# Layer-normalised cross-attention with residual, then a layer-normalised e4m3-quantised linear layer

A Trainium2 kernel in raw Bass, and a series of changes to it. Each change is traced through the code, then its result is given.

Each engine runs its own program, and semaphores alone order the programs against each other. Set-up splits the scaled `Wq` and `Wout`, keys and values into high and low fp16 parts. For each of eight batches the tensor engine builds pieces of `m_buf` and `n_buf` in `ps_x` and `ps_p`; the scalar engine stores each high part and the vector engine the remainder, which frees the slot. For each of 64 row tiles, `step` turns normalised rows, forms scores, takes a softmax, applies `n_buf` and stores the residual sum to DRAM. A last phase reloads those tiles, rounds them to e4m3 steps, multiplies by the rounded weight and adds the product, with tiles of alternating parity in double buffers.

## The inputs

The reference program's inputs, by name, type and shape:

~~~text
x: float32 [8, 1024, 1024]
ctx_512: float32 [8, 64, 256]
L0_xattn_Wq: float32 [1024, 1024]
L0_xattn_Wkv_expand: float32 [2048, 256]
L0_xattn_Wout: float32 [1024, 1024]
L0_ffn_weight: bfloat16 [1024, 1024]
~~~

## The kernel

This version passes the check below. Parts that the changes do not touch are left out, as marked.

~~~python
from contextlib import ExitStack
import concourse.bass as bass
from concourse import mybir
F32 = mybir.dt.float32
F16 = mybir.dt.float16
BF16 = mybir.dt.bfloat16
U32 = mybir.dt.uint32
ALU = mybir.AluOpType
ACT = mybir.ActivationFunctionType
AX = mybir.AxisListType
ROWS_MAX = bass.bass_isa.ReduceOp.max
P = 128
HD = 64
LN_EPS = 1e-5
E4M3_MAX = 448.0
AMAX_TO = 2.0 ** 13
M_SCALE = 2.0 ** -20
N_SCALE = 2.0 ** -14
XN_SCALE = 2.0 ** 10
P_SCALE = 2.0 ** 14
AMAX_FLOOR = 2.0 ** -40
ROUND_SHIFT = 2.0 ** 20
ROUND_LEAST = 1.5 * 2.0 ** 14
EXPONENT_BITS = 0x7F800000
HALF_BIT = 0x00400000
MASKED = -3.0e38
def xattn_ffn_kernel(nc, x, ctx, Wq, Wkv, Wout, Wffn, out):
    B, S, H = x.shape
    SK, L = ctx.shape[1:]
    NH = H // HD
    NP = NH // 2
    CT = H // P
    LT = L // P
    TB = S // P
    T = B * TB
    KEYS = B * SK
    HALF = 512
# ... lines 38 to 40 left out
    with ExitStack() as scope:
        def sb(name, shape, dt):
            return scope.enter_context(nc.sbuf_tensor(name, shape, dt))
        def sem(name):
            return scope.enter_context(nc.semaphore(name))
        x1_dram = nc.dram_tensor("x1_scratch", [T * P, H], F32, kind="Internal").ap()
        kv_dram = nc.dram_tensor("kv_scratch", [2, P, 2 * NP, KEYS], F16, kind="Internal").ap()
# ... lines 48 to 93 left out
        quant_a = sb("quant_a", [P, T], F32)
        quant_b = sb("quant_b", [P, T], F32)
        quant_a20, quant_b20 = ident[:, 0:T], ident[:, T:2 * T]
        ps_s = scope.enter_context(nc.psum_tensor("ps_s", [P, H], F32))
        ps_o = scope.enter_context(nc.psum_tensor("ps_o", [P, H], F32))
        ps_x = scope.enter_context(nc.psum_tensor("ps_x", [P, H], F32))
        ps_p = scope.enter_context(nc.psum_tensor("ps_p", [P, H], F32))
        def flat(t):
            return t[:].rearrange("p a b c -> p (a b c)")
        wq_f = flat(m_buf).bitcast(F32).rearrange("p (j c) -> p j c", c=H)
        wout_f = flat(n_buf).bitcast(F32).rearrange("p (a c) -> p a c", c=H)
        wkv_f = tile_space[:, 8:12, :].rearrange("p a (b l) -> p (a b) l", l=L)
        ctx_f = tile_space[:, 12, :].rearrange("p (a l) -> p a l", l=L)
        wkv_t = tile_space[:, 4:8, :].rearrange("p (a q) r -> p a (q r)", a=LT)
        ctx_t = tile_space[:, 3, :].rearrange("p (a k) -> p a k", a=LT)
        k_f = wo_t[:, 0].rearrange("p j c -> p (j c)").bitcast(F32).rearrange("p (j k) -> p j k", k=KEYS)
        v_f = w8_raw[:].rearrange("p j c -> p (j c)").bitcast(F32).rearrange("p (j k) -> p j k", k=KEYS)
        k_hi_t, k_lo_t = (tile_space[:, i:i + 2, :].rearrange("p a c -> p (a c)").bitcast(F16)
                          .rearrange("p (j k) -> p j k", k=KEYS) for i in (8, 10))
        v_hi_t, v_lo_t = (flat(n_buf)[:, i:i + 4096].rearrange("p (j k) -> p j k", k=KEYS) for i in (0, 4096))
        wq_nat_hi = wo_t[:, 0]
        wq_nat_lo = (tile_space[:, 4:8, :].rearrange("p a c -> p (a c)").bitcast(F16)
                     .rearrange("p (j c) -> p j c", c=H))
        NG = 2 * NP
        EVEN, ODD = slice(0, HD), slice(HD, P)
        def wq_heads(e):
            return wq_stack[:].rearrange("p (j e) c -> p e j c", e=2)[:, e]
        const_made = sem("const_made")
        diag_zeroed = sem("diag_zeroed")
        got_ctx = sem("got_ctx")
        got_wkv = [sem(f"got_wkv{q}") for q in range(4)]
# ... lines 125 to 204 left out
        w8_q = [wq_flat[:, 8192 + i * H:8192 + (i + 1) * H].bitcast(BF16) for i in range(2)]
        w8_t = wo_t[:, 0].bitcast(BF16)
        w8_ps = ps_p[:, 0:HALF].bitcast(BF16)
        X2 = 8
        x2 = [tile_space[:, i, :] for i in range(X2)]
        flat_n = flat(n_buf)
        v_t, u_t, g_t, a_t = ([flat_n[:, i * 2048:(i + 1) * 2048].bitcast(F32) for i in (k, k + 1)] for k in (0, 2, 4, 6))
        r_t = [tile_space[:, 10, :].bitcast(BF16)[:, i * H:(i + 1) * H] for i in (0, 1)]
        rt_t = [tile_space[:, 11, :].bitcast(BF16)[:, i * H:(i + 1) * H] for i in (0, 1)]
        y_t = [tile_space[:, 12, :].bitcast(BF16)[:, i * H:(i + 1) * H] for i in (0, 1)]
        r_ps = [ps_x[:, 0:HALF].bitcast(BF16), ps_p[:, 0:HALF].bitcast(BF16)]
        y_ps = [ps_s, ps_o]
        slots0 = [ps_s, ps_o, ps_x, ps_p]
        USES_CTX, USES_WKV, USES_KV = 1, 4, NG // 2
        USES0 = USES_CTX + USES_WKV + USES_KV
        def is_step(tt, n):
            return isinstance(tt, int) and tt == n
        QUAD = CT // 2
        def extra(b, tt):
            if not isinstance(tt, int):
                return QUAD
            return QUAD * ((tt > 0) + (tt > TB - 2 and not is_step(b, B - 1)))
        def x_uses(b, tt):
            return b * (TB + CT) + tt + (QUAD + 2 + extra(b, tt))
        def p_uses(b, tt):
            return b * (TB + CT) + tt + (QUAD + extra(b, tt))
        PASSES = ((0, 0), (0, 1), (1, 0))
        block = scope.enter_context(nc.Block())
        def batch(eng, b, step, unroll=False):
            step(b, 0, 0, b * TB)
            if unroll:
                for tt in range(1, 5):
                    step(b, tt, tt % 2, b * TB + tt)
            else:
                with eng.Fori(0, 2) as j:
                    step(b, 2 * j + 1, 1, b * TB + 2 * j + 1)
                    step(b, 2 * j + 2, 0, b * TB + 2 * j + 2)
            for tt in range(5, TB):
                step(b, tt, tt % 2, b * TB + tt)
        @block.sync
        def _(sp):
            sp.dma_start(ctx_f, ctx.rearrange("b k l -> (b k) l").rearrange("(a p) l -> p a l", p=P)).then_inc(got_ctx, 16)
            wkv_rows = Wkv.rearrange("(a p) l -> p a l", p=P)
            for q in range(4):
                sp.dma_start(wkv_f[:, 4 * q:4 * q + 4, :], wkv_rows[:, 4 * q:4 * q + 4, :]).then_inc(got_wkv[q], 16)
            wq_rows = Wq.rearrange("(j p) c -> p j c", p=P)
            wout_rows = Wout.rearrange("(a p) c -> p a c", p=P)
            for i in range(2):
                half = slice(4 * i, 4 * i + 4)
                sp.dma_start(wq_f[:, half, :], wq_rows[:, half, :]).then_inc(got_wq[i], 16)
            for i in range(2):
                half = slice(4 * i, 4 * i + 4)
                sp.dma_start(wout_f[:, half, :], wout_rows[:, half, :]).then_inc(got_wout[i], 16)
            def load_x(to, got, t, e):
                sp.dma_start(to[e], x_rows[bass.ds(t * P, P), :]).then_inc(got[e], 16)
# ... lines 260 to 262 left out
            def load_k(of):
                for to, swap in ((k_hilo, 0), (k_lohi, 1)):
                    for s, rows in enumerate((EVEN, ODD)):
                        for e in range(2):
                            sp.dma_start(to[rows].rearrange("d (j e) k -> d e j k", e=2)[:, e],
                                         of(s ^ swap, e)).then_inc(got_k, 16)
            def load_v(of):
                for s in range(2):
                    for rows in (EVEN, ODD):
                        sp.dma_start(v_diag[rows, s, :, rows], of(s, rows)).then_inc(got_v, 16)
            sp.wait_ge(k_split, 1)
            load_k(lambda s, e: (k_hi_t, k_lo_t)[s][(EVEN, ODD)[e], :, 0:SK])
            for i in range(4):
                sp.wait_ge(wq_split, i + 1)
                pairs = slice(2 * i, 2 * i + 2)
                for src, even_to, odd_to in ((wq_nat_hi, EVEN, ODD), (wq_nat_lo, ODD, EVEN)):
                    sp.dma_start(wq_heads(0)[even_to, pairs, :], src[EVEN, pairs, :]).then_inc(wq_moved, 16)
                    sp.dma_start(wq_heads(1)[odd_to, pairs, :], src[ODD, pairs, :]).then_inc(wq_moved, 16)
            for s, src in enumerate((k_hi_t, k_lo_t)):
                sp.dma_start(kv_dram[s, :, 0:NP, :], src).then_inc(kv_stored, 16)
            sp.wait_ge(diag_zeroed, 1)
            sp.wait_ge(v_split, 1)
            load_v(lambda s, rows: (v_hi_t, v_lo_t)[s][rows, :, 0:SK])
            for s, src in enumerate((v_hi_t, v_lo_t)):
                sp.dma_start(kv_dram[s, :, NP:NG, :], src).then_inc(kv_stored, 16)
            sp.dma_start(w8_raw[:], Wffn.rearrange("(a p) c -> p a c", p=P)).then_inc(got_w8, 16)
            for t in range(2, 4):
                sp.wait_ge(xn_ready, t - 1)
                load_x(xa, got_xa, t, t % 2)
            def next_kv(b):
                sp.wait_ge(p_full, p_uses(b - 1, 0))
                if isinstance(b, int):
                    sp.wait_ge(kv_stored, 64)
                load_k(lambda s, e: kv_dram[s, (EVEN, ODD)[e], 0:NP, bass.ds(b * SK, SK)])
                sp.wait_ge(p_full, p_uses(b - 1, 1))
                load_v(lambda s, rows: kv_dram[s, rows, NP:NG, bass.ds(b * SK, SK)])
            def step(b, tt, e, t):
                known = isinstance(t, int)
                if not known or t + 4 < T:
                    sp.wait_ge(xn_ready, t + 3)
                    load_x(xa, got_xa, t + 4, e)
                if not (known and t == 0):
                    sp.wait_ge(x1_ready, t + 1)
                if not known or t + 1 < T:
                    load_x(xr, got_xr, t + 1, 1 - e)
                if not (known and t == 0):
                    sp.dma_start(x1_dram[bass.ds((t - 1) * P, P), :], x1[1 - e]).then_inc(x1_stored[1 - e], 16)
                if is_step(tt, 0) and not (known and t >= T - TB):
                    next_kv(b + 1)
# ... lines 312 to 317 left out
            def load_x1(t, i):
                sp.dma_start(x2[i], x1_dram[bass.ds(t * P, P), :]).then_inc(got_x1[i], 16)
# ... lines 320 to 326 left out
            def store_out(t, i):
                sp.wait_ge(sum_ready, t + 1)
                sp.dma_start(out_rows[bass.ds(t * P, P), :], x2[i]).then_inc(out_stored[i], 16)
# ... lines 330 to 338 left out
            for i in range(X2):
                sp.wait_ge(out_stored[i], 16 * (T // X2))
            sp.wait_ge(kv_stored, 64)
        @block.gpsimd
        def _(pool):
            nc.gpsimd.memset(ident[:], 0.0).then_inc(const_made, 1)
            nc.gpsimd.memset(causal[:], 0.0).then_inc(const_made, 1)
            nc.gpsimd.memset(minus_half[:], -0.5).then_inc(const_made, 1)
            pool.wait_ge(const_made, 3)
            nc.gpsimd.affine_select(out=ident[:], in_=ident[:], compare_op=ALU.not_equal, fill=1.0, base=0,
                                    pattern=[[-1, P]], channel_multiplier=1).then_inc(const_made, 1)
            nc.gpsimd.affine_select(out=causal[:], in_=causal[:], compare_op=ALU.is_ge, fill=MASKED, base=0,
                                    pattern=[[-1, SK]], channel_multiplier=1).then_inc(const_made, 1)
            pool.wait_ge(const_made, 5)
            nc.gpsimd.tensor_copy(ident_bf[:], ident[:]).then_inc(const_made, 1)
            nc.gpsimd.memset(flat(v_diag), 0.0).then_inc(diag_zeroed, 1)
            pool.wait_ge(amax_rows, 1)
            nc.gpsimd.partition_all_reduce(amax4_all[:, 0:2], amax4[:, 0:2], P, ROWS_MAX).then_inc(amax_done, 1)
            def inverse_deviation(t, e):
                pool.wait_ge(var_ready, t + 1)
                nc.gpsimd.tensor_tensor(rstd[e][:], veps[e][:], minus_half[:, 0:1], ALU.pow).then_inc(rstd_ready, 1)
            inverse_deviation(0, 0)
            inverse_deviation(1, 1)
            pool.wait_ge(amax_rows, 2)
            nc.gpsimd.partition_all_reduce(amax4_all[:, 2:4], amax4[:, 2:4], P, ROWS_MAX).then_inc(amax_done, 1)
            with pool.Fori(1, TB // 2) as j:
                inverse_deviation(2 * j, 0)
                inverse_deviation(2 * j + 1, 1)
            pool.wait_ge(w_amax_rows, 1)
            nc.gpsimd.partition_all_reduce(small[:, 1:2], small[:, 0:1], P, ROWS_MAX).then_inc(w_amax_done, 1)
            with pool.Fori(TB // 2, T // 2) as j:
                inverse_deviation(2 * j, 0)
                inverse_deviation(2 * j + 1, 1)
            old, new = slice(0, T - TB), slice(T - TB, T)
            pool.wait_ge(var1_ready, 1)
            nc.gpsimd.tensor_tensor(rstd1[:, old], var1[:, old], minus_half[:, old], ALU.pow).then_inc(rstd1_ready, 1)
            pool.wait_ge(var1_ready, 2)
            nc.gpsimd.tensor_tensor(rstd1[:, new], var1[:, new], minus_half[:, new], ALU.pow).then_inc(rstd1_ready, 1)
            pool.wait_ge(x_amax_rows, 1)
            nc.gpsimd.partition_all_reduce(small[:, 3:4], small[:, 2:3], P, ROWS_MAX).then_inc(x_amax_done, 1)
            with pool.Fori(0, T // X2) as q:
                for i in range(X2):
                    pool.wait_ge(y_ready, q * X2 + i + 1)
                    nc.gpsimd.tensor_tensor(x2[i], x2[i], y_t[i % 2], ALU.add).then_inc(sum_ready, 1)
        @block.tensor
        def _(pe):
            use = [0]
            def next_slot():
                n = use[0]
                use[0] += 1
                if n >= 4:
                    pe.wait_ge(turned_read, n - 3)
                return slots0[n % 4]
# ... lines 392 to 449 left out
            def turn(to, tile, full, by=ident):
                for c in range(CT):
                    mm = nc.tensor.transpose(to[:, c * P:(c + 1) * P], tile[:, c * P:(c + 1) * P], by[:])
                mm.then_inc(full, 1)
            def turn_w8(a):
                pe.wait_ge(w8_ready, a + 1)
                turn(w8_ps, w8_q[a % 2], w8_full, ident_bf)
            def step(b, tt, e, t):
                known = isinstance(t, int)
                last = known and t >= T - TB
                xb, pb = x_uses(b, tt), p_uses(b, tt)
                if last and tt >= 2:
                    pe.wait_ge(w8_read, tt - 1)
                pe.wait_ge(p_ready, t + 1)
                pe.wait_ge(p_free, pb)
                turn(ps_p, pr, p_full)
                n_here = is_step(tt, 0)
                if n_here:
                    pe.wait_ge(got_v, 64 * b + 64)
                if not known or t + 1 < T:
                    pe.wait_ge(x_free, xb)
                    pe.wait_ge(s_read, t + 1)
                    split_product(ps_s, xt_buf, m_buf, s_full,
                                  (lambda c: make_n(c, (xb, pb + 1)[c % 2] + c // 2)) if n_here else None)
                if not known or t + 2 < T:
                    pe.wait_ge(xn_ready, t + 3)
                    if n_here:
                        pe.wait_ge(x_free, xb + QUAD)
                    turn(ps_x, xn[e], x_full)
                pe.wait_ge(p_free, pb + 1 + QUAD * n_here)
                if last and tt >= 1:
                    turn_w8(tt - 1)
                pe.wait_ge(x1_ready, t + 1)
                if is_step(tt, TB - 2) and not last:
                    pe.wait_ge(got_k, 128 * b + 256)
                    split_product(ps_o, pt_buf, n_buf, o_full, lambda c: make_m(c, (xb + 1, pb + 1)[c % 2] + c // 2))
                else:
                    split_product(ps_o, pt_buf, n_buf, o_full)
            pe.wait_ge(turned_read, USES0)
            pe.wait_ge(got_k, 128)
            pe.wait_ge(wq_moved, 16 * 16)
            for j in range(NP):
                make_m(j, j // 2)
                if j == 0:
                    pe.wait_ge(wout_sum, CT)
                if j >= 2:
                    pe.wait_ge(wt_free, j - 1)
# ... lines 497 to 499 left out
                mm.then_inc(wt_full, 1)
            pe.wait_ge(x_free, QUAD)
            pe.wait_ge(xn_ready, 1)
            turn(ps_x, xn[0], x_full)
            pe.wait_ge(wt_free, NP)
            pe.wait_ge(p_free, QUAD)
            pe.wait_ge(x_free, QUAD + 1)
            split_product(ps_s, xt_buf, m_buf, s_full)
            pe.wait_ge(xn_ready, 2)
# ... lines 509 to 511 left out
            batch(pe, B - 1, step, unroll=True)
            pe.wait_ge(w8_read, CT - 1)
            turn_w8(CT - 1)
            def turn_r(t, e, first):
                pe.wait_ge(r_ready, t + 1)
                if not first:
                    pe.wait_ge(rt_ready, t - 1)
                turn(r_ps[e], r_t[e], r_full, ident_bf)
            def linear(t, e, first):
                pe.wait_ge(rt_ready, t + 1)
                if not first:
                    pe.wait_ge(y_ready, t - 1)
                for c in range(CT):
                    for half in range(2):
                        cols = slice(half * HALF, (half + 1) * HALF)
                        mm = nc.tensor.matmul(y_ps[e][:, cols], rt_t[e][:, c * P:(c + 1) * P], w8_t[:, c, cols],
                                              start=(c == 0), stop=(c == CT - 1))
                mm.then_inc(y_full, 1)
            pe.wait_ge(w8_read, CT)
            pe.wait_ge(x1_ready, T + 1)
            turn_r(0, 0, True)
# ... lines 533 to 545 left out
        def _(act):
            def copy_out(n, to):
                act.wait_ge(turned, n + 1)
                nc.scalar.activation(to, slots0[n % 4][:].rearrange("p (a k) -> p a k", a=2), ACT.Copy).then_inc(turned_read, 1)
            copy_out(0, ctx_t)
            for q in range(4):
                copy_out(1 + q, wkv_t[:, :, q * HALF:(q + 1) * HALF])
            for g2 in range(USES_KV):
                if g2 == 6:
                    act.wait_ge(scales_made, 1)
                    for i in range(2):
                        part = slice(4 * i, 4 * i + 4)
# ... lines 558 to 560 left out
                copy_out(USES_CTX + USES_WKV + g2, kv_to[:, 2 * (g2 % 4):2 * (g2 % 4) + 2, :])
            act.wait_ge(k_split, 1)
            for i in range(4):
                pairs = slice(2 * i, 2 * i + 2)
                nc.scalar.activation(wq_nat_hi[:, pairs, :], wq_f[:, pairs, :], ACT.Copy,
                                     scale=to_f16[:, 0:1]).then_inc(wq_hi, 1)
            for a in range(CT):
                if a % 4 == 0:
                    act.wait_ge(got_wout[a // 4], 16)
                if a > 0:
                    act.wait_ge(wout_sum, a)
                nc.scalar.activation(ps_o[:], wout_f[:, a, :], ACT.Abs, accum_out=wout_sums[:, a:a + 1]).then_inc(wout_sum, 1)
            def take_hi(to, slot, full, n, scale, done):
                act.wait_ge(full, n)
                nc.scalar.activation(to, slot[:], ACT.Copy, scale=scale).then_inc(done, 1)
            def take_mn(to, c, n, scale):
                slot, full, done = ((ps_x, x_full, x_hi), (ps_p, p_full, p_hi))[c % 2]
                take_hi(to[:, 0, c, :], slot, full, n + 1, scale, done)
            def exponentials(t):
                act.wait_ge(s_read, t + 1)
                nc.scalar.activation(ex, sub, ACT.Exp, scale=score_scale[:]).then_inc(exp_done, 1)
            def deviations(t, e):
                act.wait_ge(mean_ready, t + 1)
                nc.scalar.activation(dev, x1[e], ACT.Abs, bias=neg_mean[e][:]).then_inc(dev_ready, 1)
            def quotients(a):
                if a == 0:
                    act.wait_ge(w_scale_made, 1)
                else:
                    act.wait_ge(w8_ready, a)
                nc.scalar.activation(w_tmp[0], w8_raw[:, a, :], ACT.Copy, scale=small[:, 5:6]).then_inc(w_quot, 1)
            def copy_w8(a):
                act.wait_ge(w8_full, a + 1)
                nc.scalar.activation(w8_t[:, :, a * P:(a + 1) * P], w8_ps.rearrange("p (c o) -> p c o", c=CT),
                                     ACT.Copy).then_inc(w8_read, 1)
            def step(b, tt, e, t):
                known = isinstance(t, int)
                last = known and t >= T - TB
                xb, pb = x_uses(b, tt), p_uses(b, tt)
                take_hi(pt_buf[:, 0, :], ps_p, p_full, pb + 1, P_SCALE, p_hi)
                grown = 0
                grow_n = lambda c: take_mn(n_buf, c, (xb, pb + 1)[c % 2] + c // 2, N_SCALE)
                if is_step(tt, 0):
                    grown = QUAD
                    if known and t == 0:
                        act.wait_ge(kv_stored, 64)
                    grow_n(0)
                    grow_n(1)
                if not (known and t == 0):
                    deviations(t - 1, 1 - e)
                if last:
                    quotients(tt)
                if is_step(tt, 0):
                    for c in range(2, CT):
                        grow_n(c)
                if not known or t + 2 < T:
                    take_hi(xt_buf[:, 0, :], ps_x, x_full, xb + grown + 1, XN_SCALE, x_hi)
                if last and tt >= 1:
                    copy_w8(tt - 1)
                if not known or t + 1 < T:
                    exponentials(t + 1)
                if is_step(tt, TB - 2) and not last:
                    for c in range(CT):
                        take_mn(m_buf, c, (xb + 1, pb + 1)[c % 2] + c // 2, M_SCALE)
            def take_wout(j):
                act.wait_ge(wt_full, j + 1)
                nc.scalar.activation(wo_t[:, 0, j, :], (ps_s, ps_o)[j % 2][:], ACT.Copy, scale=to_f16[:, 2:3]).then_inc(wt_hi, 1)
            act.wait_ge(wq_moved, 16 * 16)
            take_mn(m_buf, 0, 0, M_SCALE)
            take_mn(m_buf, 1, 0, M_SCALE)
            act.wait_ge(scales_made, 2)
            for j in range(NP):
                take_wout(j)
                if j + 2 < NP:
                    take_mn(m_buf, j + 2, (j + 2) // 2, M_SCALE)
            act.wait_ge(kv_stored, 32)
            take_hi(xt_buf[:, 0, :], ps_x, x_full, QUAD + 1, XN_SCALE, x_hi)
            nc.scalar.activation(v_hi_t, v_f, ACT.Copy, scale=to_f16[:, 3:4]).then_inc(v_hi, 1)
# ... lines 638 to 644 left out
            deviations(T - 1, 1)
            def values(t, i, e, first):
                act.wait_ge(got_x1[i], (t - i) * (16 // X2) + 16)
                if not first:
                    act.wait_ge(g_done, t - 1)
                nc.scalar.activation(u_t[e], x2[i], ACT.Identity, bias=quant_b20[:, bass.ds(t, 1)],
                                     scale=quant_a20[:, bass.ds(t, 1)]).then_inc(u_ready, 1)
                if e == 0:
                    if not first:
                        act.wait_ge(a_done, t - 1)
                    nc.scalar.activation(v_t[e], x2[i], ACT.Identity, bias=quant_b[:, bass.ds(t, 1)],
                                         scale=quant_a[:, bass.ds(t, 1)]).then_inc(v_ready, 1)
            def copy_rt(t, e, first):
                act.wait_ge(r_full, t + 1)
                if not first:
                    act.wait_ge(y_full, t - 1)
                nc.scalar.activation(rt_t[e], r_ps[e], ACT.Copy).then_inc(rt_ready, 1)
            def scaled(t, e, first):
                act.wait_ge(y_full, t + 1)
                if not first:
                    act.wait_ge(sum_ready, t - 1)
                nc.scalar.activation(y_t[e], y_ps[e][:], ACT.Copy, scale=small[:, 8:9]).then_inc(y_ready, 1)
            act.wait_ge(quant_ready, 1)
            for t in range(3):
                values(t, t, t % 2, t < 2)
            for t in range(2):
                copy_rt(t, t, True)
                values(t + 3, t + 3, (t + 3) % 2, False)
            def step2(t, i, first=False):
                e, ahead = i % 2, (i + 5) % X2
                scaled(t, e, first)
                copy_rt(t + 2, e, False)
                values(t + 5, ahead, ahead % 2, False)
            for t in range(3):
                step2(t, t, t < 2)
            with act.Fori(0, T // X2 - 1) as q:
                for i in range(3, 3 + X2):
                    step2(q * X2 + i, i % X2)
            for t in range(T - 5, T):
                scaled(t, t % 2, False)
                if t + 2 < T:
                    copy_rt(t + 2, t % 2, False)
        @block.vector
        def _(dve):
            steps = [0]
            def then(ins):
                steps[0] += 1
                ins.then_inc(dve_step, 1)
                dve.wait_ge(dve_step, steps[0])
            for i in range(2):
                dve.wait_ge(got_wq[i], 16)
                nc.vector.tensor_reduce(small[:, 4 + i:5 + i], wq_f[:, 4 * i:4 * i + 4, :], AX.XY, ALU.max,
                                        apply_absolute_value=True).then_inc(dve_step, 1)
            dve.wait_ge(turned_read, USES_CTX + USES_WKV + 4)
            nc.vector.tensor_reduce(amax4[:, 1:2], k_f, AX.XY, ALU.max, apply_absolute_value=True).then_inc(dve_step, 1)
            steps[0] = 3
            dve.wait_ge(dve_step, steps[0])
            nc.vector.tensor_tensor(amax4[:, 0:1], small[:, 4:5], small[:, 5:6], ALU.max).then_inc(amax_rows, 1)
            def powers(cols, done):
                dve.wait_ge(amax_done, done)
                then(nc.vector.tensor_scalar(amax4_all[:, cols], amax4_all[:, cols], AMAX_FLOOR, None, ALU.max))
                then(nc.vector.tensor_scalar(amax4_all[:, cols].bitcast(U32), amax4_all[:, cols].bitcast(U32),
                                             EXPONENT_BITS, None, ALU.bitwise_and))
                then(nc.vector.tensor_scalar(from_f16[:, cols], amax4_all[:, cols], 1.0 / AMAX_TO, None, ALU.mult))
                then(nc.vector.reciprocal(to_f16[:, cols], from_f16[:, cols]))
            powers(slice(0, 2), 1)
            nc.vector.tensor_scalar(score_scale[:], from_f16[:, 0:1], from_f16[:, 1:2],
                                    1.0 / (M_SCALE * XN_SCALE * HD ** 0.5), ALU.mult, ALU.mult).then_inc(scales_made, 1)
            for i in range(2):
                part = slice(4 * i, 4 * i + 4)
                dve.wait_ge(k_hi, i + 1)
                lo = nc.vector.scalar_tensor_tensor(out=k_lo_t[:, part, :], in0=k_f[:, part, :], scalar=to_f16[:, 1:2],
                                                    in1=k_hi_t[:, part, :], op0=ALU.mult, op1=ALU.subtract)
                lo.then_inc((dve_step, k_split)[i], 1)
            steps[0] += 1
            dve.wait_ge(turned_read, USES0)
# ... lines 721 to 727 left out
            def take_lo(to, hi, slot, n, scale, hi_done, free):
                dve.wait_ge(hi_done, n)
                nc.vector.scalar_tensor_tensor(out=to, in0=slot[:], scalar=scale, in1=hi, op0=ALU.mult,
                                               op1=ALU.subtract).then_inc(free, 1)
            def take_mn(to, c, n, scale):
                slot, done, free = ((ps_x, x_hi, x_free), (ps_p, p_hi, p_free))[c % 2]
                take_lo(to[:, 1, c, :], to[:, 0, c, :], slot, n + 1, scale, done, free)
            def variance(t, e):
                dve.wait_ge(got_xa[e], (t - e) * 8 + 16)
                for half in range(2):
                    nc.vector.bn_stats(stats_a[:, half, :], xa[e][:, half * HALF:(half + 1) * HALF]).then_inc(a_stats, 1)
                dve.wait_ge(a_stats, 2 * t + 2)
                nc.vector.memset(wait_carrier[:], 0.0)
                nc.vector.bn_aggr(mv_a[e][:], stats_a[:].rearrange("p a b -> p (a b)")).then_inc(a_aggr, 1)
                dve.wait_ge(a_aggr, t + 1)
                nc.vector.tensor_scalar(veps[e][:], mv_a[e][:, 1:2], LN_EPS, None, ALU.add).then_inc(var_ready, 1)
            def normalise(t, e):
                dve.wait_ge(rstd_ready, t + 1)
                nc.vector.tensor_scalar(xn[e], xa[e], mv_a[e][:, 0:1], rstd[e][:], ALU.subtract,
                                        ALU.mult).then_inc(xn_ready, 1)
            def heads(ap):
                return ap.rearrange("p (h k) -> p h k", h=NH)
            def across(ap):
                return ap.unsqueeze(2).to_broadcast([P, NH, SK])
            def mask_scores(t):
                dve.wait_ge(s_full, t + 1)
                nc.vector.tensor_tensor(heads(ps_s[:]), heads(ps_s[:]),
                                        causal[:].unsqueeze(1).to_broadcast([P, NH, SK]), ALU.add).then_inc(masked, 1)
            def maxima(t, masks=None):
                if masks is None:
                    dve.wait_ge(s_full, t + 1)
                else:
                    dve.wait_ge(masked, masks)
                nc.vector.tensor_reduce(hmax[:], heads(ps_s[:]), AX.X, ALU.max).then_inc(max_done, 1)
                dve.wait_ge(max_done, t + 1)
                nc.vector.tensor_tensor(heads(sub), heads(ps_s[:]), across(hmax[:]), ALU.subtract).then_inc(s_read, 1)
            def probabilities(t):
                dve.wait_ge(exp_done, t + 1)
                nc.vector.tensor_reduce(hsum[:], heads(ex), AX.X, ALU.add).then_inc(sum_done, 1)
                dve.wait_ge(sum_done, t + 1)
                nc.vector.reciprocal(hinv[:], hsum[:]).then_inc(inv_done, 1)
                dve.wait_ge(inv_done, t + 1)
                nc.vector.tensor_tensor(heads(pr), heads(ex), across(hinv[:]), ALU.mult).then_inc(p_ready, 1)
            def residual(t, e, stored=True):
                dve.wait_ge(o_full, t + 1)
                dve.wait_ge(got_xr[e], (t - e) * 8 + 16)
# ... lines 774 to 783 left out
                dve.wait_ge(b_aggr, t + 1)
                nc.vector.tensor_scalar(neg_mean[e][:], mv_b[:, 0:1], -1.0, None, ALU.mult).then_inc(mean_ready, 1)
                nc.vector.tensor_copy(mean1[:, bass.ds(t, 1)], mv_b[:, 0:1]).then_inc(kept, 1)
                nc.vector.tensor_scalar(var1[:, bass.ds(t, 1)], mv_b[:, 1:2], LN_EPS, None, ALU.add).then_inc(kept, 1)
            def peak(t):
                dve.wait_ge(dev_ready, t + 1)
                nc.vector.tensor_reduce(peak1[:, bass.ds(t, 1)], dev, AX.X, ALU.max).then_inc(x1_done, 1)
            def round_e4m3(rounded, v, u, g, s):
                then(nc.vector.tensor_scalar(g.bitcast(U32), u.bitcast(U32), EXPONENT_BITS, HALF_BIT,
                                             ALU.bitwise_and, ALU.bitwise_or))
                then(nc.vector.scalar_tensor_tensor(out=s, in0=g, scalar=ROUND_LEAST, in1=v, op0=ALU.max, op1=ALU.add))
                return nc.vector.scalar_tensor_tensor(out=rounded, in0=g, scalar=ROUND_LEAST, in1=s, op0=ALU.max,
                                                      op1=ALU.subtract)
# ... lines 797 to 807 left out
            def step(b, tt, e, t):
                known = isinstance(t, int)
                last = known and t >= T - TB
                xb, pb = x_uses(b, tt), p_uses(b, tt)
                take_lo(pt_buf[:, 1, :], pt_buf[:, 0, :], ps_p, pb + 1, P_SCALE, p_hi, p_free)
                norm = not known or t + 3 < T
                grown = 0
                grow_n = lambda c: take_mn(n_buf, c, (xb, pb + 1)[c % 2] + c // 2, N_SCALE)
                grow_m = lambda c: take_mn(m_buf, c, (xb + 1, pb + 1)[c % 2] + c // 2, M_SCALE)
                if is_step(tt, 0):
                    grown = QUAD
                    grow_n(0)
                if not (known and t == 0):
                    residual(t - 1, 1 - e, stored=not (known and t < 3))
                if is_step(tt, 0):
                    grow_n(1)
                if norm:
                    variance(t + 3, 1 - e)
                if is_step(tt, 0):
                    grow_n(2)
                if not (known and t == 0):
                    peak(t - 1)
                if norm:
                    normalise(t + 3, 1 - e)
                if is_step(tt, 0):
                    for c in range(3, CT):
                        grow_n(c)
                if not known or t + 1 < T:
                    if is_step(tt, TB - 1):
                        mask_scores(t + 1)
                        maxima(t + 1, masks=b + 2)
                    else:
                        maxima(t + 1)
                if not known or t + 2 < T:
                    take_lo(xt_buf[:, 1, :], xt_buf[:, 0, :], ps_x, xb + grown + 1, XN_SCALE, x_hi, x_free)
                grow = is_step(tt, TB - 2) and not last
                if grow:
                    grow_m(0)
                if not known or t + 1 < T:
                    probabilities(t + 1)
                if grow:
                    for c in range(1, CT):
                        grow_m(c)
                if known and t == 3:
                    dve.wait_ge(got_w8, 16)
                    nc.vector.tensor_reduce(small[:, 0:1], w8_raw[:], AX.XY, ALU.max,
                                            apply_absolute_value=True).then_inc(w_amax_rows, 1)
                if known and t == 6:
                    dve.wait_ge(w_amax_done, 1)
                    then(nc.vector.tensor_scalar(small[:, 4:5], small[:, 1:2], 1.0 / E4M3_MAX, 1e-12, ALU.mult, ALU.max))
                    nc.vector.reciprocal(small[:, 5:6], small[:, 4:5]).then_inc(w_scale_made, 1)
                if last:
                    if tt == 1:
                        dve.wait_ge(kept, 2 * (T - TB))
                        nc.vector.tensor_copy(small[:, 15:16], mv_b[:, 0:1]).then_inc(var1_ready, 1)
                    quantise_w8(tt)
            def take_wout(j):
                dve.wait_ge(wt_hi, j + 1)
                nc.vector.scalar_tensor_tensor(out=wo_t[:, 1, j, :], in0=(ps_s, ps_o)[j % 2][:], scalar=to_f16[:, 2:3],
                                               in1=wo_t[:, 0, j, :], op0=ALU.mult, op1=ALU.subtract).then_inc(wt_free, 1)
            variance(0, 0)
            variance(1, 1)
            dve.wait_ge(wq_moved, 16 * 16)
            normalise(0, 0)
            normalise(1, 1)
            take_mn(m_buf, 0, 0, M_SCALE)
            dve.wait_ge(wout_sum, CT)
            nc.vector.tensor_reduce(amax4[:, 2:3], wout_sums[:], AX.X, ALU.add).then_inc(amax_rows, 1)
            take_mn(m_buf, 1, 0, M_SCALE)
            powers(slice(2, 4), 2)
            nc.vector.tensor_scalar(out_scale[:], from_f16[:, 2:3], from_f16[:, 3:4],
                                    1.0 / (N_SCALE * P_SCALE), ALU.mult, ALU.mult).then_inc(scales_made, 1)
            for j in range(NP):
                take_wout(j)
                if j + 2 < NP:
                    take_mn(m_buf, j + 2, (j + 2) // 2, M_SCALE)
            take_lo(xt_buf[:, 1, :], xt_buf[:, 0, :], ps_x, QUAD + 1, XN_SCALE, x_hi, x_free)
            dve.wait_ge(v_hi, 1)
            nc.vector.scalar_tensor_tensor(out=v_lo_t, in0=v_f, scalar=to_f16[:, 3:4], in1=v_hi_t, op0=ALU.mult,
                                           op1=ALU.subtract).then_inc(v_split, 1)
            variance(2, 0)
            mask_scores(0)
            maxima(0, masks=1)
            take_lo(xt_buf[:, 1, :], xt_buf[:, 0, :], ps_x, QUAD + 2, XN_SCALE, x_hi, x_free)
            normalise(2, 0)
            probabilities(0)
            nc.vector.memset(wait_carrier[:], 0.0).then_inc(x1_ready, 1)
            batch(dve, 0, step, unroll=True)
            with dve.Fori(1, B - 1) as b:
                batch(dve, b, step)
            batch(dve, B - 1, step, unroll=True)
            residual(T - 1, 1)
            dve.wait_ge(kept, 2 * T)
            nc.vector.tensor_copy(small[:, 15:16], mv_b[:, 0:1]).then_inc(var1_ready, 1)
            peak(T - 1)
            dve.wait_ge(rstd1_ready, 2)
            dve.wait_ge(x1_done, T)
            then(nc.vector.tensor_tensor(quant_a20, peak1[:], rstd1[:], ALU.mult))
            nc.vector.tensor_reduce(small[:, 2:3], quant_a20, AX.X, ALU.max).then_inc(x_amax_rows, 1)
            dve.wait_ge(x_amax_done, 1)
            then(nc.vector.tensor_scalar(small[:, 6:7], small[:, 3:4], 1.0 / E4M3_MAX, 1e-12, ALU.mult, ALU.max))
            then(nc.vector.reciprocal(small[:, 7:8], small[:, 6:7]))
            then(nc.vector.tensor_scalar(quant_a[:], rstd1[:], small[:, 7:8], None, ALU.mult))
            then(nc.vector.scalar_tensor_tensor(out=quant_b[:], in0=mean1[:], scalar=-1.0, in1=quant_a[:], op0=ALU.mult,
                                                op1=ALU.mult))
            nc.vector.tensor_scalar(small[:, 8:9], small[:, 6:7], small[:, 4:5], None, ALU.mult).then_inc(dve_step, 1)
            nc.vector.tensor_scalar(quant_a20, quant_a[:], ROUND_SHIFT, None, ALU.mult).then_inc(dve_step, 1)
            steps[0] += 2
            dve.wait_ge(dve_step, steps[0])
            nc.vector.tensor_scalar(quant_b20, quant_b[:], ROUND_SHIFT, None, ALU.mult).then_inc(quant_ready, 1)
            def constant_g(t, e, first=False):
                dve.wait_ge(u_ready, t + 1)
                if not first:
                    dve.wait_ge(r_ready, t - 1)
                nc.vector.tensor_scalar(g_t[e].bitcast(U32), u_t[e].bitcast(U32), EXPONENT_BITS, HALF_BIT,
                                        ALU.bitwise_and, ALU.bitwise_or).then_inc(g_done, 1)
            def value_v(t, i, first=False):
                dve.wait_ge(got_x1[i], (t - i) * (16 // X2) + 16)
                if not first:
                    dve.wait_ge(a_done, t - 1)
                nc.vector.tensor_scalar(v_t[1], x2[i], quant_a[:, bass.ds(t, 1)], quant_b[:, bass.ds(t, 1)], ALU.mult,
                                        ALU.add).then_inc(v_odd, 1)
            def rounded(t, e, first=False):
                dve.wait_ge(a_done, t + 1)
                if not first:
                    dve.wait_ge(r_full, t - 1)
                nc.vector.scalar_tensor_tensor(out=r_t[e], in0=g_t[e], scalar=ROUND_LEAST, in1=a_t[e], op0=ALU.max,
                                               op1=ALU.subtract).then_inc(r_ready, 1)
            def two_tiles(base, i, before, last=False):
                t, pairs = base + i, before + i // 2 + 1
                first = isinstance(t, int) and t == 0
# ... lines 939 to 960 left out
_INS = ['x', 'ctx_512', 'L0_xattn_Wq', 'L0_xattn_Wkv_expand', 'L0_xattn_Wout', 'L0_ffn_weight']
_OUTS = [((8, 1024, 1024), 'float32')]
def kernel(**inputs):
# ... lines 964 to 969 left out
    for name in _INS:
        a = _np.ascontiguousarray(inputs[name])
        arrays[f"in_{name}_dram"] = a
        args.append(nc.dram_tensor(f"in_{name}_dram", a.shape, _mybir.dt.from_np(a.dtype), kind="ExternalInput").ap())
    for i, (shape, dtype) in enumerate(_OUTS):
        dt = _mybir.dt.from_np(_np.dtype(dtype))
        args.append(nc.dram_tensor(f"out_{i}_dram", shape, dt, kind="ExternalOutput").ap())
# ... lines 977 to 980 left out
~~~

## The check

Each version is built for the chip and then run in the instruction-level simulator with its race detector on. The run must end, and the outputs must be finite and agree with the reference within bounds. A version can fail by a data race (a PSUM bank conflict among them), a semaphore race, a deadlock, NaN or inf, wrong values, a read of memory that it has not written, or a refusal by the build. The simulator fills memory that was never written with NaN and refuses most reads of bytes that still belong to an earlier tile.

## Change 1, to the kernel above

~~~diff
--- before.py
+++ after.py
@@ -217,17 +217,15 @@
         slots0 = [ps_s, ps_o, ps_x, ps_p]
         USES_CTX, USES_WKV, USES_KV = 1, 4, NG // 2
         USES0 = USES_CTX + USES_WKV + USES_KV
-        def is_step(tt, n):
-            return isinstance(tt, int) and tt == n
         QUAD = CT // 2
-        def extra(b, tt):
+        def extra(tt):
             if not isinstance(tt, int):
                 return QUAD
-            return QUAD * ((tt > 0) + (tt > TB - 2 and not is_step(b, B - 1)))
+            return QUAD * ((tt > 0) + (tt > TB - 2))
         def x_uses(b, tt):
-            return b * (TB + CT) + tt + (QUAD + 2 + extra(b, tt))
+            return b * (TB + CT) + tt + (QUAD + 2 + extra(tt))
         def p_uses(b, tt):
-            return b * (TB + CT) + tt + (QUAD + extra(b, tt))
+            return b * (TB + CT) + tt + (QUAD + extra(tt))
         PASSES = ((0, 0), (0, 1), (1, 0))
         block = scope.enter_context(nc.Block())
         def batch(eng, b, step, unroll=False):
@@ -241,6 +239,8 @@
                     step(b, 2 * j + 2, 0, b * TB + 2 * j + 2)
             for tt in range(5, TB):
                 step(b, tt, tt % 2, b * TB + tt)
+        def is_step(tt, n):
+            return isinstance(tt, int) and tt == n
         @block.sync
         def _(sp):
             sp.dma_start(ctx_f, ctx.rearrange("b k l -> (b k) l").rearrange("(a p) l -> p a l", p=P)).then_inc(got_ctx, 16)
@@ -665,22 +665,28 @@
                     act.wait_ge(sum_ready, t - 1)
                 nc.scalar.activation(y_t[e], y_ps[e][:], ACT.Copy, scale=small[:, 8:9]).then_inc(y_ready, 1)
             act.wait_ge(quant_ready, 1)
-            for t in range(3):
-                values(t, t, t % 2, t < 2)
-            for t in range(2):
-                copy_rt(t, t, True)
-                values(t + 3, t + 3, (t + 3) % 2, False)
-            def step2(t, i, first=False):
-                e, ahead = i % 2, (i + 5) % X2
-                scaled(t, e, first)
-                copy_rt(t + 2, e, False)
-                values(t + 5, ahead, ahead % 2, False)
-            for t in range(3):
-                step2(t, t, t < 2)
+            values(0, 0, 0, True)
+            values(1, 1, 1, True)
+            copy_rt(0, 0, True)
+            values(2, 2, 0, False)
+            copy_rt(1, 1, True)
+            values(3, 3, 1, False)
+            scaled(0, 0, True)
+            copy_rt(2, 0, False)
+            values(4, 4, 0, False)
+            scaled(1, 1, True)
+            copy_rt(3, 1, False)
+            values(5, 5, 1, False)
+            def step2(t, i):
+                scaled(t, i % 2, False)
+                copy_rt(t + 2, i % 2, False)
+                values(t + 4, (i + 4) % X2, i % 2, False)
+            for t in range(2, 4):
+                step2(t, t)
             with act.Fori(0, T // X2 - 1) as q:
-                for i in range(3, 3 + X2):
-                    step2(q * X2 + i, i % X2)
-            for t in range(T - 5, T):
+                for i in range(X2):
+                    step2(q * X2 + 4 + i, (4 + i) % X2)
+            for t in range(T - 4, T):
                 scaled(t, t % 2, False)
                 if t + 2 < T:
                     copy_rt(t + 2, t % 2, False)
~~~

The change drops the last-batch exception from `extra`, moves `is_step` below `batch`, and has the scalar engine run `values` four tiles ahead instead of five. Two things are to be checked: whether `x_uses` and `p_uses` equal the uses made of `ps_x` and `ps_p` at every step of batch `B - 1`, and whether the new `values` order leaves every wait reachable.

`B`, `TB` and `CT` are 8 and `QUAD` is 4. `p_free` rises 4 times in set-up for the odd pieces of `m_buf`, then 16 times in each of batches 0 to 6: eight turns of `pr`, four odd pieces of `n_buf`, four of `m_buf`. In batch 7 `not last` excludes `m_buf`. Before its step 7 the count is 4 + 112 + 7 + 4 = 127. There `QUAD * ((tt > 0) + (tt > TB - 2))` is 8, so `p_uses(7, 7)` is 112 + 7 + 12 = 131.

`pe.wait_ge(p_free, pb)` therefore asks for 131 against 127. The next rise of `p_free` is the vector engine's `take_lo` for `pt_buf`, which waits for `p_hi` 132. The scalar engine's `take_hi` waits for `p_full` 132, and `p_full` rises next by `turn(ps_p, pr, p_full)`, queued behind the tensor engine's own wait. The circle is closed.

`is_step` is defined before any engine body calls it. The reordered `values` calls stand behind `act.wait_ge(quant_ready, 1)`, after every step, so they are not reached.

Verdict: it deadlocks.

Result: the version deadlocked.

~~~text
DeadlockException: Deadlock detected!
simulate(): machine quiescent with 32 timeline(s) still parked — deadlock:
  core 0 I-3374: parked on DeviceAcquire { device: Engine { engine: PE, component: WAIT_STAGE }, role: OTHER, parts: DeviceParts { mask: 65535, mode: 0 } }
  core 0 I-3374: parked on SemWait { wait: SyncWait { sync_type: semaphore, id: 143, ant_name: Some("p_free"), wait_mode: sem_ge_imm, wait_value: Some(131), wait_reg: None }, receive_overhead_ns: 29 }
  core 0 I-3375: parked on DeviceAcquire { device: Engine { engine: PE, component: WAIT_STAGE }, role: OTHER, parts: DeviceParts { mask: 65535, mode: 0 } }
  core 0 I-3376: parked on DeviceAcquire { device: Engine { engine: PE, component: WAIT_STAGE }, role: OTHER, parts: DeviceParts { mask: 65535, mode: 0 } }
[cut]
~~~

## Change 2, to the kernel above

~~~diff
--- before.py
+++ after.py
@@ -106,7 +106,7 @@
         ctx_f = tile_space[:, 12, :].rearrange("p (a l) -> p a l", l=L)
         wkv_t = tile_space[:, 4:8, :].rearrange("p (a q) r -> p a (q r)", a=LT)
         ctx_t = tile_space[:, 3, :].rearrange("p (a k) -> p a k", a=LT)
-        k_f = wo_t[:, 0].rearrange("p j c -> p (j c)").bitcast(F32).rearrange("p (j k) -> p j k", k=KEYS)
+        k_f = wo_t[:, 1].rearrange("p j c -> p (j c)").bitcast(F32).rearrange("p (j k) -> p j k", k=KEYS)
         v_f = w8_raw[:].rearrange("p j c -> p (j c)").bitcast(F32).rearrange("p (j k) -> p j k", k=KEYS)
         k_hi_t, k_lo_t = (tile_space[:, i:i + 2, :].rearrange("p a c -> p (a c)").bitcast(F16)
                           .rearrange("p (j k) -> p j k", k=KEYS) for i in (8, 10))
~~~

The change moves the view `k_f` from the first half of `wo_t`, `wo_t[:, 0]`, to the second, `wo_t[:, 1]`. Two things are to be checked: whether no other data is live in the bytes of `wo_t[:, 1]` from the first write of `k_f` to its last read, and whether all reads of `k_f` end before `take_wout` on the vector engine writes `wo_t[:, 1, j]`.

`wo_t[:, 1]` has eight rows of 1024 fp16 values per partition, which is the room that `k_f` needs for 8 by 512 fp32 values. `wq_nat_hi` and `w8_t` are views of `wo_t[:, 0]`, and the scalar engine's `take_wout` writes `wo_t[:, 0, j, :]`. The other half receives the remainders of `Wout` from the vector engine's `take_wout`, starting at `j` 0. No printed line uses that half for anything else before `take_wout`, so it passes from `k_f` to those remainders.

The vector engine's reduction of `k_f` is counted in `dve_step` and waited for at 3. Its two subtractions into `k_lo_t` wait for `k_hi` 1 and 2, the counts of the high parts that they subtract, so the reads of `k_f` that made those parts have ended as well. The first adds to `dve_step`, on which the `then` calls of `powers(slice(2, 4), 2)` wait before `take_wout(0)`; the second raises `k_split`.

The scalar engine passes `act.wait_ge(k_split, 1)` before its own `take_wout(0)`, which raises `wt_hi` to 1. The vector engine's `take_wout(0)` waits for that 1. Each write of `wo_t[:, 1, j, :]` therefore follows the reads of `k_f`.

Verdict: it passes the check.

Result: the version passed the check.

## Change 3, to the kernel above

This one passes the check and is taken as given; later changes start from it.

~~~diff
--- before.py
+++ after.py
@@ -665,22 +665,28 @@
                     act.wait_ge(sum_ready, t - 1)
                 nc.scalar.activation(y_t[e], y_ps[e][:], ACT.Copy, scale=small[:, 8:9]).then_inc(y_ready, 1)
             act.wait_ge(quant_ready, 1)
-            for t in range(3):
-                values(t, t, t % 2, t < 2)
-            for t in range(2):
-                copy_rt(t, t, True)
-                values(t + 3, t + 3, (t + 3) % 2, False)
-            def step2(t, i, first=False):
-                e, ahead = i % 2, (i + 5) % X2
-                scaled(t, e, first)
-                copy_rt(t + 2, e, False)
-                values(t + 5, ahead, ahead % 2, False)
-            for t in range(3):
-                step2(t, t, t < 2)
+            values(0, 0, 0, True)
+            values(1, 1, 1, True)
+            copy_rt(0, 0, True)
+            values(2, 2, 0, False)
+            copy_rt(1, 1, True)
+            values(3, 3, 1, False)
+            scaled(0, 0, True)
+            copy_rt(2, 0, False)
+            values(4, 4, 0, False)
+            scaled(1, 1, True)
+            copy_rt(3, 1, False)
+            values(5, 5, 1, False)
+            def step2(t, i):
+                scaled(t, i % 2, False)
+                copy_rt(t + 2, i % 2, False)
+                values(t + 4, (i + 4) % X2, i % 2, False)
+            for t in range(2, 4):
+                step2(t, t)
             with act.Fori(0, T // X2 - 1) as q:
-                for i in range(3, 3 + X2):
-                    step2(q * X2 + i, i % X2)
-            for t in range(T - 5, T):
+                for i in range(X2):
+                    step2(q * X2 + 4 + i, (4 + i) % X2)
+            for t in range(T - 4, T):
                 scaled(t, t % 2, False)
                 if t + 2 < T:
                     copy_rt(t + 2, t % 2, False)
~~~

## Change 4, on top of change 3

~~~diff
--- before.py
+++ after.py
@@ -609,9 +609,13 @@
                     deviations(t - 1, 1 - e)
                 if last:
                     quotients(tt)
+                grown = 0
                 if is_step(tt, 0):
-                    for c in range(2, CT):
-                        grow_n(c)
+                    grown = QUAD
+                    if known and t == 0:
+                        act.wait_ge(kv_stored, 64)
+                    for c in range(CT):
+                        take_mn(n_buf, c, (xb, pb + 1)[c % 2] + c // 2, N_SCALE)
                 if not known or t + 2 < T:
                     take_hi(xt_buf[:, 0, :], ps_x, x_full, xb + grown + 1, XN_SCALE, x_hi)
                 if last and tt >= 1:
~~~

The change makes the later `n_buf` loop in the scalar engine's `step` run over all `CT` pieces, with its own `grown` and `kv_stored` wait, while the earlier `grow_n(0)` and `grow_n(1)` stay. Two things are to be checked: whether `x_hi` and `p_hi` rise once per use of `ps_x` and `ps_p`, and whether every `take_mn` reads its slot while it holds piece `c`.

At `tt` 0 of batch 0, `xb` is 6 and `pb` is 4. `grow_n(0)` raises `x_hi` and `grow_n(1)` raises `p_hi`; the loop then runs `c` from 0 to 7 and takes both pieces again. `x_hi` rises five times for the four uses of `ps_x` by pieces 0, 2, 4 and 6, and `p_hi` five times likewise.

The second `take_mn` of piece 0 waits for `x_full` 7, which `make_n(0, 6)` had raised before the first read. That first read raised `x_hi` to 7, on which the vector engine's `take_lo` raises `x_free` to 7, and `make_n(2, 7)` is the next use of `ps_x`. Its end is `x_full` 8, for which the second read does not wait. That read can meet matmuls into the same banks, a `PSUM_COLLISION` by the Trainium skill, page "PSUM — Partial Sum Buffer".

A second fault needs the second read to end, so it comes later: `x_hi` 8 lets the vector engine subtract piece 2 before its high part is stored.

Verdict: it fails with a data race.

Result: the version failed with a data race.

~~~text
PsumBankConflict: PSUM bank conflict (core 0): Activation READ(ps_x) and the earlier PE WRITE(ps_x) both use PSUM bank 4, partitions 0-31, and nothing orders them: the earlier instruction is PE instruction #497 and engine Activation is only synchronized with PE instructions through #488. Two engines may not access one 2048-byte PSUM bank within the same 32-partition quadrant at the same time, reads included and whether or not their bytes overlap (here partitions 0-127 on PE and 0-127 on Activation): the bank is one single-ported RAM per partition and the hardware does not arbitrate. On trn2 the NEFF runs to completion and NRT reports TRAINIUM_NC_ERROR_TYPE_PSUM_COLLISION (NRT_EXEC_COMPLETED_WITH_ERR, code 1004), a colliding read can return corrupted data and a colliding Activation or DVE write is mostly dropped; measured for every pairing of a PE write, an Activation read or write and a DVE read or write in one block, clean across quadrants and across banks. Order the two with a semaphore wait, or put them on different banks. (neuron-cc's scheduler fences such pairs, in a pass concourse does not run; Tile serializes the accesses to each PSUM bank.)
[cut]
~~~
